# Feed-forward weight preparation: order of work, PSUM banks and semaphore counts across the engines

A Trainium2 kernel in raw Bass, reviewed for correctness before it was run.

## The reference

~~~python
import numpy as np
import jax
import jax.numpy as jnp
def _softmax(x, axis=-1):
    return jax.nn.softmax(x, axis=axis)
def _gelu(x):
    return jax.nn.gelu(x, approximate=True)
def _silu(x):
    return jax.nn.silu(x)
def _sigmoid(x):
    return jax.nn.sigmoid(x)
def _layernorm(x, axis=-1, eps=1e-05):
    m = jnp.mean(x, axis=axis, keepdims=True)
    v = jnp.var(x, axis=axis, keepdims=True)
    return (x - m) / jnp.sqrt(v + eps)
def _scatter_add(tgt, idx, src, axis=0):
    return tgt.at[idx].add(src)
def _segment_sum(src, seg, n):
    return jax.ops.segment_sum(src, seg, n)
kernel_name = 'mk_hybrid_d1_jaxref_r4_88188e'
def setup_inputs(seed: int=0):
    np.random.seed(seed)
    _w = jnp.asarray
    def _L0_attn_a_setup():
        import jax, jax.numpy as jnp
        import numpy as np
        EPS = 1e-05
        key = jax.random.key(seed)
        ks = jax.random.split(key, 16)
        B, T, D = (8, 512, 256)
        Hh, KD, VD, LR, GLR = (4, 128, 256, 32, 64)
        s = 0.02
        w = lambda k, shape: jax.random.normal(k, shape, jnp.float32) * s
        return {'hidden_states': jax.random.normal(ks[0], (B, T, D), jnp.float32), 'mu_x': w(ks[1], (D,)), 'W_x1': w(ks[2], (5 * LR, D)), 'W_x2': w(ks[3], (D, 5 * LR)), 'x_bias': jnp.zeros((5, D), jnp.float32), 'W_r': w(ks[4], (KD, D)), 'W_k': w(ks[5], (KD, D)), 'W_v': w(ks[6], (VD, D)), 'W_g': w(ks[7], (VD, D)), 'A_w': w(ks[8], (GLR, D)), 'B_w': w(ks[9], (KD, GLR)), 'b_w': jnp.zeros((KD,), jnp.float32), 'bonus': w(ks[10], (Hh, KD // Hh)), 'gn_weight': jnp.ones((VD,), jnp.float32), 'gn_bias': jnp.zeros((VD,), jnp.float32), 'W_o': w(ks[11], (D, VD))}
    _L0_attn_a_in = _L0_attn_a_setup()
    def _L0_attn_b_setup():
        import jax, jax.numpy as jnp
        import numpy as np
        import math
        def _alibi_slopes(n_heads):
            def pow2(n):
                start = 2 ** (-2 ** (-(math.log2(n) - 3)))
                return [start ** i for i in range(n)]
            if math.log2(n_heads).is_integer():
                slopes = pow2(n_heads)
            else:
                closest = 2 ** math.floor(math.log2(n_heads))
                slopes = pow2(closest) + _alibi_slopes(2 * closest).tolist()[0::2][:n_heads - closest]
            return np.asarray(slopes, dtype=np.float32)
        key = jax.random.key(seed)
        ks = jax.random.split(key, 4)
        B, L, D = (2, 512, 256)
        s = 1.0 / math.sqrt(D)
        return {'x': jax.random.normal(ks[0], (B, L, D), jnp.float32), 'Wqkv': jax.random.normal(ks[1], (D, 3 * D), jnp.float32) * s, 'bqkv': jnp.zeros((3 * D,), jnp.float32), 'Wout': jax.random.normal(ks[2], (D, D), jnp.float32) * s, 'bout': jnp.zeros((D,), jnp.float32)}
    _L0_attn_b_in = _L0_attn_b_setup()
    def _L0_ffn_setup():
        import jax, jax.numpy as jnp
        import numpy as np
        def _bitlinear(x, w_latent):
            scale = jax.lax.stop_gradient(jnp.clip(jnp.mean(jnp.abs(w_latent), axis=1, keepdims=True), 1e-05, None))
            tern = jnp.clip(jnp.round(w_latent / scale), -1.0, 1.0)
            w = w_latent + jax.lax.stop_gradient(tern - w_latent)
            return x @ (w * scale).T
        key = jax.random.key(seed)
        ks = jax.random.split(key, 6)
        dim, hidden, rank = (256, 1024, 16)
        B, S = (4, 1024)
        x = jax.random.normal(ks[0], (B, S, dim), dtype=jnp.float32)
        w_fc = 0.02 * jax.random.normal(ks[1], (hidden, dim), dtype=jnp.float32)
        w_proj = 0.02 * jax.random.normal(ks[2], (dim, hidden), dtype=jnp.float32)
        u = 0.02 * jax.random.normal(ks[3], (hidden, rank), dtype=jnp.float32)
        v = 0.02 * jax.random.normal(ks[4], (rank, dim), dtype=jnp.float32)
        fast_b = jax.random.normal(ks[5], (rank, rank), dtype=jnp.float32)
        gate = jnp.float32(0.05)
        return {'x': x, 'fast_b': fast_b, 'w_fc': w_fc, 'w_proj': w_proj, 'u': u, 'v': v, 'gate': gate}
    _L0_ffn_in = _L0_ffn_setup()
    _d = {'L0_attn_a_hidden_states': _L0_attn_a_in['hidden_states'], 'L0_attn_a_mu_x': _L0_attn_a_in['mu_x'], 'L0_attn_a_W_x1': _L0_attn_a_in['W_x1'], 'L0_attn_a_W_x2': _L0_attn_a_in['W_x2'], 'L0_attn_a_x_bias': _L0_attn_a_in['x_bias'], 'L0_attn_a_W_r': _L0_attn_a_in['W_r'], 'L0_attn_a_W_k': _L0_attn_a_in['W_k'], 'L0_attn_a_W_v': _L0_attn_a_in['W_v'], 'L0_attn_a_W_g': _L0_attn_a_in['W_g'], 'L0_attn_a_A_w': _L0_attn_a_in['A_w'], 'L0_attn_a_B_w': _L0_attn_a_in['B_w'], 'L0_attn_a_b_w': _L0_attn_a_in['b_w'], 'L0_attn_a_bonus': _L0_attn_a_in['bonus'], 'L0_attn_a_gn_weight': _L0_attn_a_in['gn_weight'], 'L0_attn_a_gn_bias': _L0_attn_a_in['gn_bias'], 'L0_attn_a_W_o': _L0_attn_a_in['W_o'], 'L0_attn_b_Wqkv': _L0_attn_b_in['Wqkv'], 'L0_attn_b_bqkv': _L0_attn_b_in['bqkv'], 'L0_attn_b_Wout': _L0_attn_b_in['Wout'], 'L0_attn_b_bout': _L0_attn_b_in['bout'], 'L0_ffn_fast_b': _L0_ffn_in['fast_b'], 'L0_ffn_w_fc': _L0_ffn_in['w_fc'], 'L0_ffn_w_proj': _L0_ffn_in['w_proj'], 'L0_ffn_u': _L0_ffn_in['u'], 'L0_ffn_v': _L0_ffn_in['v'], 'L0_ffn_gate': _L0_ffn_in['gate']}
    _x0 = _d['L0_attn_a_hidden_states']
    _d['L0_attn_a_hidden_states'] = jax.random.normal(jax.random.fold_in(jax.random.key(seed), 1), (8, 1024, 256), dtype=_x0.dtype)
    del _x0
    return _d
def reference(L0_attn_a_hidden_states, L0_attn_a_mu_x, L0_attn_a_W_x1, L0_attn_a_W_x2, L0_attn_a_x_bias, L0_attn_a_W_r, L0_attn_a_W_k, L0_attn_a_W_v, L0_attn_a_W_g, L0_attn_a_A_w, L0_attn_a_B_w, L0_attn_a_b_w, L0_attn_a_bonus, L0_attn_a_gn_weight, L0_attn_a_gn_bias, L0_attn_a_W_o, L0_attn_b_Wqkv, L0_attn_b_bqkv, L0_attn_b_Wout, L0_attn_b_bout, L0_ffn_fast_b, L0_ffn_w_fc, L0_ffn_w_proj, L0_ffn_u, L0_ffn_v, L0_ffn_gate):
    def _L0_attn_a_ref(hidden_states, mu_x, W_x1, W_x2, x_bias, W_r, W_k, W_v, W_g, A_w, B_w, b_w, bonus, gn_weight, gn_bias, W_o):
        import jax, jax.numpy as jnp
        import numpy as np
        EPS = 1e-05
        B, T, D = hidden_states.shape
        Hh = bonus.shape[0]
        x = hidden_states
        shifted = jnp.pad(x, ((0, 0), (1, 0), (0, 0)))[:, :T]
        delta = shifted - x
        lr = W_x1.shape[0] // 5
        z = jnp.tanh((x + delta * mu_x) @ W_x1.T).reshape(B, T, 5, lr)
        mus = jnp.einsum('blnr,dnr->blnd', z, W_x2.reshape(D, 5, lr)) + x_bias
        r_mu, w_mu, k_mu, v_mu, g_mu = (mus[:, :, i] for i in range(5))
        r = (x + delta * r_mu) @ W_r.T
        w = jnp.tanh((x + delta * w_mu) @ A_w.T) @ B_w.T + b_w
        k = (x + delta * k_mu) @ W_k.T
        v = (x + delta * v_mu) @ W_v.T
        g = (x + delta * g_mu) @ W_g.T
        K = W_r.shape[0] // Hh
        V = W_v.shape[0] // Hh
        r = r.reshape(B, T, Hh, K)
        k = k.reshape(B, T, Hh, K)
        w = -jnp.exp(w.reshape(B, T, Hh, K))
        v = v.reshape(B, T, Hh, V)
        u = bonus
        def step(S, inp):
            q_t, k_t, v_t, w_t = inp
            kv = k_t[..., :, None] * v_t[..., None, :]
            o_t = jnp.einsum('bhk,bhkv->bhv', q_t, S + u[None, :, :, None] * kv)
            S = jnp.exp(w_t)[..., None] * S + kv
            return (S, o_t)
        S0 = jnp.zeros((B, Hh, K, V), dtype=x.dtype)
        xs = (jnp.swapaxes(r, 0, 1), jnp.swapaxes(k, 0, 1), jnp.swapaxes(v, 0, 1), jnp.swapaxes(w, 0, 1))
        _, o = jax.lax.scan(step, S0, xs)
        o = jnp.swapaxes(o, 0, 1)
        mean = o.mean(-1, keepdims=True)
        var = o.var(-1, keepdims=True)
        o = (o - mean) / jnp.sqrt(var + EPS)
        o = o.reshape(B, T, Hh * V) * gn_weight + gn_bias
        o = o * jax.nn.silu(g)
        return o @ W_o.T
    def _L0_attn_b_ref(x, Wqkv, bqkv, Wout, bout):
        import jax, jax.numpy as jnp
        import numpy as np
        import math
        def _alibi_slopes(n_heads):
            def pow2(n):
                start = 2 ** (-2 ** (-(math.log2(n) - 3)))
                return [start ** i for i in range(n)]
            if math.log2(n_heads).is_integer():
                slopes = pow2(n_heads)
            else:
                closest = 2 ** math.floor(math.log2(n_heads))
                slopes = pow2(closest) + _alibi_slopes(2 * closest).tolist()[0::2][:n_heads - closest]
            return np.asarray(slopes, dtype=np.float32)
        n_heads = 16
        B, L, D = x.shape
        head_dim = D // n_heads
        qkv = (x @ Wqkv + bqkv).reshape(B, L, 3, n_heads, head_dim)
        q, k, v = (qkv[:, :, 0], qkv[:, :, 1], qkv[:, :, 2])
        scores = jnp.einsum('bqhd,bkhd->bhqk', q, k) / math.sqrt(head_dim)
        pos = jnp.arange(L)
        bias = -jnp.abs(pos[None, :] - pos[:, None]).astype(jnp.float32)
        slopes = jnp.asarray(_alibi_slopes(n_heads))
        scores = scores + slopes[None, :, None, None] * bias[None, None]
        probs = jax.nn.softmax(scores, axis=-1)
        out = jnp.einsum('bhqk,bkhd->bqhd', probs, v).reshape(B, L, D)
        return out @ Wout + bout
    def _L0_ffn_ref(x, fast_b, w_fc, w_proj, u, v, gate):
        import jax, jax.numpy as jnp
        import numpy as np
        def _bitlinear(x, w_latent):
            scale = jax.lax.stop_gradient(jnp.clip(jnp.mean(jnp.abs(w_latent), axis=1, keepdims=True), 1e-05, None))
            tern = jnp.clip(jnp.round(w_latent / scale), -1.0, 1.0)
            w = w_latent + jax.lax.stop_gradient(tern - w_latent)
            return x @ (w * scale).T
        h = _bitlinear(x, w_fc) + gate * (x @ v.T @ fast_b.T @ u.T)
        r = jnp.maximum(h, 0.0)
        return _bitlinear(r * r, w_proj)
    x = L0_attn_a_hidden_states
    x = x + _L0_attn_a_ref(_layernorm(x, axis=-1), L0_attn_a_mu_x, L0_attn_a_W_x1, L0_attn_a_W_x2, L0_attn_a_x_bias, L0_attn_a_W_r, L0_attn_a_W_k, L0_attn_a_W_v, L0_attn_a_W_g, L0_attn_a_A_w, L0_attn_a_B_w, L0_attn_a_b_w, L0_attn_a_bonus, L0_attn_a_gn_weight, L0_attn_a_gn_bias, L0_attn_a_W_o)
    x = x + _L0_ffn_ref(_layernorm(x, axis=-1), L0_ffn_fast_b, L0_ffn_w_fc, L0_ffn_w_proj, L0_ffn_u, L0_ffn_v, L0_ffn_gate)
    x = x + _L0_attn_b_ref(_layernorm(x, axis=-1), L0_attn_b_Wqkv, L0_attn_b_bqkv, L0_attn_b_Wout, L0_attn_b_bout)
    x = x + _L0_ffn_ref(_layernorm(x, axis=-1), L0_ffn_fast_b, L0_ffn_w_fc, L0_ffn_w_proj, L0_ffn_u, L0_ffn_v, L0_ffn_gate)
    return x
_drawn_inputs = setup_inputs
def setup_inputs(seed=0):
    import zlib
    import numpy as np
    out = dict(_drawn_inputs(seed))
    spreads = {'L0_attn_a_x_bias': (0.0, 0.379),
     'L0_attn_a_b_w': (0.0, 0.8),
     'L0_attn_a_gn_weight': (1.0, 0.6),
     'L0_attn_a_gn_bias': (0.0, 0.8),
     'L0_attn_b_bqkv': (0.0, 0.28),
     'L0_attn_b_bout': (0.0, 0.1)}
    factors = {'L0_attn_a_mu_x': 8.0,
     'L0_attn_a_W_x1': 7.776,
     'L0_attn_a_W_x2': 7.727,
     'L0_attn_a_A_w': 8.0,
     'L0_attn_a_B_w': 8.0,
     'L0_attn_a_bonus': 8.0,
     'L0_ffn_fast_b': 8.0,
     'L0_ffn_u': 8.0,
     'L0_ffn_v': 8.0}
    for name, (base, spread) in spreads.items():
        noise = np.random.default_rng([zlib.crc32(name.encode()), seed]).standard_normal(out[name].shape)
        drawn = base * np.exp(spread * noise) if base else spread * noise
        out[name] = jnp.asarray(drawn.astype(out[name].dtype))
    for name, factor in factors.items():
        out[name] = (out[name] * factor).astype(out[name].dtype)
    return out
~~~

## The kernel before

This version passed the check below.

Parts that the change does not touch are left out, as marked.

~~~python
import math
from contextlib import ExitStack
import numpy as np
from concourse import mybir
from concourse.bass import AP
F32 = mybir.dt.float32
BF16 = mybir.dt.bfloat16
F32R = mybir.dt.float32r
I32 = mybir.dt.int32
ALU = mybir.AluOpType
ACT = mybir.ActivationFunctionType
AX = mybir.AxisListType
P = 128
BATCH, SEQ, DIM = 8, 1024, 256
KT = DIM // P
TOKENS = BATCH * SEQ
BANK = 512
CHUNK = BANK
CT = CHUNK // P
CHUNKS = TOKENS // CHUNK
EPS = 1e-5
LOWEST = -3.0e38
HEADS_A, KD, VD, LOWRANK, GATERANK, MIXES = 4, 128, 256, 32, 64, 5
HK, HV = KD // HEADS_A, VD // HEADS_A
SUB = 32
BLOCK = 64
NEARBY = 6
LEVEL = [0] + [BLOCK + l * BLOCK // 2 for l in range(NEARBY)]
LEVELS_ADDED = NEARBY - 1
TREE = 7
HIDDEN, RANK = 1024, 16
HT = HIDDEN // P
HEADS, HD, GROUP = 16, 16, 4
GROUPS = HEADS // GROUP
QB = SEQ // P
HALVES = SEQ // BANK
MAIN = 3 * HD
BIASROWS = 2 * QB - 2
SHIFTROW = MAIN + BIASROWS
STACK = SHIFTROW + 2
ROWGROUPS = P // STACK
# ... lines 42 to 45 left out
def constants():
# ... lines 47 to 74 left out
    c["c_unit"] = np.tile(np.eye(STACK), (ROWGROUPS, 1))
# ... lines 76 to 105 left out
def recurrent_mixer(nc, banks, x_in, x_out, d):
    with nc.cleanup_on_exit(), ExitStack() as ctx:
        sb = lambda n, s, dt=F32: ctx.enter_context(nc.sbuf_tensor("a_" + n, s, dt))
        sem = lambda n: nc.alloc_semaphore("a_" + n)
        X_BUFS = 5
# ... lines 111 to 178 left out
        ORDER = (1, 0, 2, 3, 4)
        MIXED = ((0, 0), (1, 0), (0, 1), (1, 1), (2, 0), (3, 0), (2, 1), (3, 1), (4, 0), (4, 1))
        SCALED = [max(i for i, (j, _) in enumerate(MIXED) if j == mix) + 1 for mix in range(MIXES)]
        FIRSTS, WEIGHTS = 4, 6 + 1 + 6 + 4 + 2 * KT
        Z_ROWS = (P, 2 * LOWRANK)
        TURNS = range(-3, CHUNKS + 3)
# ... lines 185 to 197 left out
        def tensor(pe):
# ... lines 199 to 206 left out
            def low_rank(c, m):
# ... lines 208 to 211 left out
                pe.matmul(b[0:rows, :], w_x1[:, 0, m * P:m * P + rows], mixed_x[:, 0, :], start=True, stop=False)
                pe.matmul(b[0:rows, :], w_x1[:, 1, m * P:m * P + rows], mixed_x[:, 1, :], start=False, stop=True).then_inc(z_ready, 1)
            def mix_in(c, first):
                z = zs[c % 2]
                if c == 0 and first == 0:
                    pe.wait_ge(weights_in, 16 * WEIGHTS)
                    pe.wait_ge(readied, 1)
                pe.wait_ge(z_made, 2 * c + 2)
                for i in (first, first + 1):
# ... lines 221 to 226 left out
                    pe.matmul(b, w_x2[rows, n, kt * P:(kt + 1) * P], z[rows, n * LOWRANK // P, :],
                              start=True, stop=True, tile_position=(rows.start, 0)).then_inc(mu_ready, 1)
            def project(c, w, j, name, used_up, ready, rows=P):
                b, (used, n) = ring.take((name, c), used_up)
                pe.wait_ge(used, n)
                pe.wait_ge(*mixed(c, j))
                pe.matmul(b[0:rows, :], w[:, 0, :], mix(j)[:, 0, :], start=True, stop=False)
                pe.matmul(b[0:rows, :], w[:, 1, :], mix(j)[:, 1, :], start=False, stop=True).then_inc(ready, 1)
            def low(c):
                project(c, w_a, 0, "low", (low_made, c + 1), low_ready, GATERANK)
# ... lines 237 to 240 left out
            def decays(c):
                b, (used, n) = ring.take(("w", c), (decay_made, 2 * c + 1))
                pe.wait_ge(used, n)
                pe.wait_ge(low_made, c + 1)
                pe.matmul(b, w_b[:, :], gate_low[:, :], start=True, stop=True).then_inc(w_ready, 1)
            def values(c, h):
                b, (used, n) = ring.take(("v", c, h), (v_made, 2 * c + h + 1))
# ... lines 248 to 255 left out
            def gates(c, m):
# ... lines 257 to 259 left out
                pe.matmul(b, w_g[:, 0, m * P:(m + 1) * P], mix(4)[:, 0, :], start=True, stop=False)
                pe.matmul(b, w_g[:, 1, m * P:(m + 1) * P], mix(4)[:, 1, :], start=False, stop=True).then_inc(g_ready, 1)
            def pair_products(c, i):
                qs, ks = q_up[c % 2], k_up[c % 2]
# ... lines 264 to 270 left out
                for heads in ((0, 2), (1, 3)):
# ... lines 272 to 286 left out
                    if heads[0] == 0:
                        last.then_inc(half_multiplied, 1)
                        b, (used, n) = ring.take(("k", c, i), (k_tok_made, t + 1))
                        pe.wait_ge(used, n)
                        pe.transpose(b[:, 0:P], ks[TREE][:, tok:tok + P], ident[:, :]).then_inc(k_turned, 1)
                        pe.wait_ge(half_multiplied, t + 1)
                last.then_inc(multiplied, 1)
# ... lines 294 to 326 left out
            def project_out(c, i):
# ... lines 328 to 330 left out
                pe.matmul(b[:, 0:DIM], o_t[:, 0, i * P:(i + 1) * P], w_o[:, 0, :], start=True, stop=False)
                pe.matmul(b[:, 0:DIM], o_t[:, 1, i * P:(i + 1) * P], w_o[:, 1, :], start=False, stop=True).then_inc(y_ready, 1)
            pe.wait_ge(first_in, 16 * FIRSTS)
            pe.wait_ge(zeroed, 1)
# ... lines 335 to 369 left out
        def scalar(act):
# ... lines 371 to 374 left out
            def take_turned(c, kt):
# ... lines 376 to 379 left out
                if c >= 1:
                    act.wait_ge(carried, c)
                act.activation(xn_t[c % 2][:, kt, 1:], ring.at["xt", c, kt], ACT.Copy).then_inc(xt_made, 1)
            def take_low_rank(c, m):
                rows = Z_ROWS[m]
# ... lines 385 to 388 left out
            def low(c):
                if c == 0:
                    act.wait_ge(weights_in, 16 * WEIGHTS)
                    act.wait_ge(readied, 1)
                act.wait_ge(low_ready, c + 1)
# ... lines 394 to 403 left out
            def queries(c):
                act.wait_ge(r_ready, c + 1)
                used_up(c - 2)
                act.activation(q[c % 2][:, :], ring.at["r", c], ACT.Copy).then_inc(q_made, 1)
            def keys(c):
                act.wait_ge(k_ready, c + 1)
                used_up(c - 2)
                act.activation(k[c % 2][:, :], ring.at["k", c], ACT.Copy).then_inc(k_made, 1)
            def take_values(c, h):
                two = slice(2 * h, 2 * h + 2)
                act.wait_ge(v_ready, 2 * c + h + 1)
                used_up(c - 2)
                act.activation(v[c % 2][:, two, :], ring.at["v", c, h].rearrange("p (t n) -> p t n", t=2),
                               ACT.Copy).then_inc(v_made, 1)
            def take_gates(c, m):
                act.wait_ge(g_ready, 2 * c + m + 1)
# ... lines 420 to 422 left out
            def level(c, l):
# ... lines 424 to 433 left out
                act.activation(blocks(ks[l + 1][:, :])[:, :, 1, :], blocks(ks[l][:, :])[:, :, 1, :],
                               ACT.Copy).then_inc(tree_act, 1)
            def pair_products(c, i):
                t = CT * c + i
# ... lines 438 to 446 left out
                if t >= 2:
                    act.wait_ge(kv_ready, t - 1)
                act.activation(k_tok[t % 2][:, :], ring.at["k", c, i][:, 0:P], ACT.Copy).then_inc(k_tok_made, 1)
                for at in range(0, P, BLOCK):
                    rows = slice(at, at + BLOCK)
                    last = act.activation(weights[rows, :, rows], near[rows, :, :], ACT.Copy)
                last.then_inc(near_placed, 1)
            def output(c, i):
                act.wait_ge(o_ready, CT * c + i + 1)
                if c >= 2:
                    act.wait_ge(o_turned, 2 * (c - 1))
                act.activation(o_bufs[c % 2][:, i, :], ring.at["o", c, i][:, 0:VD], ACT.Copy).then_inc(o_made, 1)
            def squares(c):
                act.wait_ge(o_made, CT * (c + 1))
# ... lines 461 to 500 left out
        def vector(dve):
# ... lines 502 to 536 left out
            def mix_in(c, first):
                if c == 0 and first == 0:
                    dve.wait_ge(weights_in, 16 * WEIGHTS)
                    get_ready()
                for i in (first, first + 1):
# ... lines 542 to 664 left out
        def gpsimd(pool):
# ... lines 666 to 686 left out
            def level(c, l):
# ... lines 688 to 694 left out
                else:
                    if c == 0:
                        pool.wait_ge(weights_in, 16 * WEIGHTS)
                    pool.wait_ge(k_made, c + 1)
                    pool.wait_ge(decay_made, 2 * c + 2)
# ... lines 700 to 747 left out
        def sync(sp):
# ... lines 749 to 758 left out
            load(0)
            sp.dma_start(ident[:, :], d["c_ident"]).then_inc(first_in, 16)
            sp.dma_start(mu_x[:, :], d["mu_x"]).then_inc(first_in, 16)
            again = slice((MIXES - 1) * LOWRANK, MIXES * LOWRANK)
            sp.dma_start(w_x1[:, :, 0:MIXES * LOWRANK], tiled(d["W_x1"])).then_inc(first_in, 16)
            sp.dma_start(w_x1[:, :, MIXES * LOWRANK:], tiled(d["W_x1"][:, again])).then_inc(first_in, 16)
            for n in range(MIXES):
                r = n * LOWRANK % P
                sp.dma_start(w_x2[r:r + LOWRANK, n, :], d["W_x2"][n * LOWRANK:(n + 1) * LOWRANK, :]).then_inc(weights_in, 16)
            sp.dma_start(w_x2[LOWRANK:2 * LOWRANK, MIXES - 1, :], d["W_x2"][again, :]).then_inc(weights_in, 16)
            sp.dma_start(x_bias[:, :, :], d["x_bias"]).then_inc(weights_in, 16)
            for t, name in ((w_r, "W_r"), (w_k, "W_k"), (w_v, "W_v"), (w_g, "W_g"), (w_o, "W_o"), (w_a, "A_w")):
                sp.dma_start(t[:, :, :], tiled(d[name])).then_inc(weights_in, 16)
            sp.dma_start(w_b[:, :], d["B_w"]).then_inc(weights_in, 16)
            sp.dma_start(b_w[:, :], column(d["b_w"])).then_inc(weights_in, 16)
            sp.dma_start(bonus[:, :], column(d["bonus"].rearrange("h k -> (h k)"))).then_inc(weights_in, 16)
            sp.dma_start(mask[:, :], d["c_mask"]).then_inc(weights_in, 16)
            for kt in range(KT):
                sp.dma_start(gn_w[:, kt:kt + 1], column(d["gn_weight"][kt * P:(kt + 1) * P])).then_inc(weights_in, 16)
                sp.dma_start(gn_b[:, kt:kt + 1], column(d["gn_bias"][kt * P:(kt + 1) * P])).then_inc(weights_in, 16)
            for c in range(1, X_BUFS - 1):
                load(c)
# ... lines 781 to 791 left out
def feed_forward(nc, banks, x_in, x_out, d, tag, prepared):
    with nc.cleanup_on_exit(), ExitStack() as ctx:
        sb = lambda n, s, dt=F32: ctx.enter_context(nc.sbuf_tensor(f"{tag}_{n}", s, dt))
        sem = lambda n: nc.alloc_semaphore(f"{tag}_{n}")
        MAIN_ROWS, HI_ROWS, LO_ROWS = (0, 2 * RANK, 4 * RANK), (0, RANK, 2 * RANK), 4 * RANK
        ROWS = 5 * RANK
        X_BUFS = 5
# ... lines 799 to 838 left out
        if first_use:
# ... lines 840 to 843 left out
            low_product, low_copied, low_split = sem("low_product"), sem("low_copied"), sem("low_split")
            diagonal_made, row_ready, row_made = sem("diagonal_made"), sem("row_ready"), sem("row_made")
        NORMALIZE, UP, DOWN = 8, HT, 2 * CT
        normal, high, back = ([banks[:, i, :] for i in r] for r in (range(2), range(2, 5), range(5, 8)))
        WEIGHTS = 5
        FC_TURNS, PROJ_TURNS = HT, KT * HT // CT
# ... lines 850 to 856 left out
                             *([(NORMALIZE, normalize(c + 2), 1)] if c + 2 < CHUNKS else []))
        def ternary_turns():
            fc_part = [(m, m, 0, KT) for m in range(HT)]
            return fc_part, [(FC_TURNS + m * (HT // CT) + n, m, n * CT, CT) for m in range(KT) for n in range(HT // CT)]
        def tensor(pe):
            def prepare_weights():
                if not first_use:
                    pe.wait_ge(kept_moved, 16 * len(kept))
                    return
                def turn_ternary(turns, first_row):
                    for turn, m, at, count in turns:
                        b, s = banks[:, turn % 5, :], tern[(first_row + m) % 2]
                        pe.wait_ge(tern_made, first_row + m + 1)
                        if turn >= 5:
                            pe.wait_ge(tern_t_made, turn - 4)
                        for i in range(count):
                            last = pe.transpose(b[:, i * P:(i + 1) * P], s[:, (at + i) * P:(at + i + 1) * P], ident[:, :])
                        last.then_inc(tern_turned, 1)
                fc_part, proj_part = ternary_turns()
                pe.wait_ge(x_lo_made, KT)
                turn_ternary(fc_part, 0)
                pe.wait_ge(weights_in, 16 * WEIGHTS)
                pe.wait_ge(u_steps, 5)
                for m in range(HT):
                    if m >= 2:
                        pe.wait_ge(u_t_made, m - 1)
                    pe.transpose(banks[0:ROWS, 5 + m % 2, 0:P], u3[:, m, :], ident[:, :]).then_inc(u_turned, 1)
                for kt in range(KT):
                    if kt:
                        pe.wait_ge(low_copied, 1)
                    pe.matmul(banks[:, 7, 0:RANK], v[:, kt * P:(kt + 1) * P], fast_b[:, :],
                              start=True, stop=True).then_inc(low_product, 1)
                turn_ternary(proj_part, HT)
                for kt in range(KT):
                    pe.wait_ge(diagonal_made, kt + 1)
                    if kt:
                        pe.wait_ge(row_made, 1)
                    pe.matmul(banks[:, 7, 0:P], ones[:, :], diagonal[:, kt, :], start=True, stop=True).then_inc(row_ready, 1)
                pe.wait_ge(tern_t_made, FC_TURNS + PROJ_TURNS)
                pe.wait_ge(row_made, KT)
                pe.wait_ge(low_split, 2)
                pe.wait_ge(u_t_made, HT)
            def normalize(c):
                x_hi, x_lo = x_hi_bufs[c % 2], x_lo_bufs[c % 2]
                yield from steps(3)
                for kt in range(KT):
                    b = normal[(3 * c + kt) % 2]
                    chunk, part = divmod(3 * c + kt - 2, 3)
                    if chunk >= 0 and part == 2:
                        pe.wait_ge(low_made, chunk + 1)
                    elif chunk >= 0:
                        pe.wait_ge(x_lo_made, 2 * chunk + part + 1)
                    for i in range(CT):
                        if kt == 0:
                            pe.wait_ge(xn_made, CT * c + i + 1)
                        last = pe.transpose(b[:, i * P:(i + 1) * P], xn[i][:, kt * P:(kt + 1) * P], ident[:, :])
                    last.then_inc(xn_turned, 1)
                    yield
                if c == 0:
                    prepare_weights()
                yield
                b = normal[(3 * c + 2) % 2]
                pe.wait_ge(x_lo_made, 2 * c + 2)
                passes = [(kt, w, s) for kt in range(KT) for w, s in ((low_by_hi, x_hi), (low_by_lo, x_lo))]
                for n, (kt, w, s) in enumerate(passes):
                    last = pe.matmul(b[0:ROWS, :], w[:, kt, :], s[:, kt, :], start=n == 0, stop=n == len(passes) - 1)
                last.then_inc(low_ready, 1)
                yield from steps(2)
            def up(c):
                x_hi, x_lo, low = x_hi_bufs[c % 2], x_lo_bufs[c % 2], low_bufs[c % 2]
                for m in range(HT):
# ... lines 928 to 934 left out
                    if m == 0:
                        pe.wait_ge(low_made, c + 1)
                    pe.matmul(b, u3_t[:, cols], low[:, :], start=False, stop=True).then_inc(h_ready, 1)
                    yield
            def down(c):
# ... lines 940 to 944 left out
                        pe.wait_ge(y_scaled, use - 2)
                    for m in range(HT):
                        if i == 0:
                            pe.wait_ge(r_lo_made, HT * c + m + 1)
                        pe.matmul(b[:, 0:DIM], r_hi[par][:, m, i * P:(i + 1) * P], proj_t[:, m, :], start=m == 0, stop=False)
                        last = pe.matmul(b[:, 0:DIM], r_lo[par][:, m, i * P:(i + 1) * P], proj_t[:, m, :],
                                         start=False, stop=m == HT - 1)
                        if m == HT // 2:
                            yield
                    last.then_inc(y_ready, 1)
                    yield
            pe.wait_ge(ident_in, 16)
            schedule(down, up, normalize)
        def scalar(act):
            def prepare_weights():
                if not first_use:
                    act.wait_ge(kept_moved, 16 * len(kept))
                    return
                fc_part, proj_part = ternary_turns()
                for out_t, turns in ((fc_t, fc_part), (proj_t, proj_part)):
                    if out_t is proj_t:
                        for m in range(HT):
                            act.wait_ge(u_turned, m + 1)
                            act.activation(u3_t[:, m * P:(m + 1) * P], banks[0:ROWS, 5 + m % 2, 0:P], ACT.Copy).then_inc(u_t_made, 1)
                    for turn, m, at, count in turns:
                        act.wait_ge(tern_turned, turn + 1)
                        act.activation(out_t[:, at:at + count, m * P:(m + 1) * P],
                                       banks[:, turn % 5, 0:count * P].rearrange("p (i n) -> p i n", n=P),
                                       ACT.Copy).then_inc(tern_t_made, 1)
                for kt in range(KT):
                    act.wait_ge(row_ready, kt + 1)
                    act.activation(scale_row[:, kt * P:(kt + 1) * P], banks[:, 7, 0:P], ACT.Copy).then_inc(row_made, 1)
            def normalize(c):
                x_hi, low = x_hi_bufs[c % 2], low_bufs[c % 2]
                yield from steps(3)
                for kt in range(KT):
                    act.wait_ge(xn_turned, 2 * c + kt + 1)
                    if c >= 2:
                        act.wait_ge(h_ready, HT * (c - 1))
                    act.activation(x_hi[:, kt, :], normal[(3 * c + kt) % 2], ACT.Copy).then_inc(x_hi_made, 1)
                    yield
                if c == 0:
                    prepare_weights()
                yield
                act.wait_ge(low_ready, c + 1)
                if c >= 2:
                    act.wait_ge(h_ready, HT * (c - 1))
                act.activation(low[:, :], normal[(3 * c + 2) % 2][0:ROWS, :], ACT.Copy).then_inc(low_hi_made, 1)
                yield from steps(2)
            def up(c):
                for m in range(HT):
                    use = HT * c + m
                    act.wait_ge(h_ready, use + 1)
# ... lines 998 to 1009 left out
        def vector(dve):
            def prepare_weights():
# ... lines 1012 to 1014 left out
                def find_scales(w, rows, cols, scale, first_row, base):
                    these = slice(first_row, first_row + rows)
                    dve.tensor_reduce(scale[:, 0:rows], w[:, :, :], axis=AX.X, op=ALU.add,
                                      apply_absolute_value=True).then_inc(scales, 1)
                    dve.wait_ge(scales, base + 1)
                    dve.tensor_scalar(scale[:, 0:rows], scale[:, 0:rows], 1.0 / (cols * P), 1e-5, ALU.mult, ALU.max).then_inc(scales, 1)
# ... lines 1021 to 1023 left out
                    dve.wait_ge(scales, base + 3)
                def make_ternary(w, rows, cols, first_row, turned):
                    width = cols * P
                    for m in range(rows):
                        use = first_row + m
                        if use % 2:
                            if use >= 2:
                                dve.wait_ge(tern_made, use - 1)
                            dve.tensor_scalar(below[1][:, 0:width], w[:, m, :], lower[:, use:use + 1], None, ALU.is_lt).then_inc(below_made_here, 1)
                            dve.wait_ge(below_made_here, use // 2 + 1)
                        else:
                            dve.wait_ge(below_made, use // 2 + 1)
                        if use >= 2:
                            dve.wait_ge(tern_turned, turned(use - 2))
                        dve.scalar_tensor_tensor(out=tern[use % 2][:, 0:width], in0=w[:, m, :], scalar=upper[:, use:use + 1],
                                                 in1=below[use % 2][:, 0:width], op0=ALU.is_gt, op1=ALU.subtract).then_inc(tern_made, 1)
                turned = lambda use: use + 1 if use < HT else FC_TURNS + (use - HT + 1) * (HT // CT)
                dve.wait_ge(fc_in, 16)
                find_scales(fc, HT, KT, scale_fc, 0, 0)
                make_ternary(fc, HT, KT, 0, turned)
                dve.wait_ge(weights_in, 16 * WEIGHTS)
                find_scales(proj, KT, HT, scale_proj, HT, 3)
                dve.reciprocal(gate_fc[:, :], scale_fc[:, :]).then_inc(u_steps, 1)
                dve.wait_ge(u_steps, 1)
                dve.tensor_scalar(gate_fc[:, :], gate_fc[:, :], gate[:, 0:1], None, ALU.mult).then_inc(u_steps, 1)
                dve.wait_ge(u_steps, 2)
                dve.tensor_tensor(u[:, :, :], u[:, :, :], spread(gate_fc[:, :], RANK), ALU.mult).then_inc(u_steps, 1)
                dve.wait_ge(u_steps, 3)
                dve.tensor_copy(u_hi[:, :, :], u[:, :, :]).then_inc(u_steps, 1)
                dve.wait_ge(u_steps, 4)
                dve.wait_ge(cleared, 1)
                for at in HI_ROWS:
                    dve.tensor_copy(u3[:, :, at:at + RANK], u_hi[:, :, :].bitcast(F32))
                dve.tensor_tensor(u3[:, :, LO_ROWS:LO_ROWS + RANK], u[:, :, :], u_hi[:, :, :].bitcast(F32), ALU.subtract).then_inc(u_steps, 1)
                for kt in range(KT):
                    dve.wait_ge(low_product, kt + 1)
                    dve.tensor_copy(low_in[:, kt, :], banks[:, 7, 0:RANK]).then_inc(low_copied, 1)
                dve.wait_ge(low_copied, KT)
                for at in MAIN_ROWS:
                    dve.tensor_copy(low_by_hi[:, :, at:at + RANK], low_in[:, :, :])
                    last = dve.tensor_copy(low_by_lo[:, :, at:at + RANK], low_in[:, :, :])
                last.then_inc(low_split, 1)
                dve.wait_ge(low_split, 1)
                dve.tensor_tensor(low_by_hi[:, :, RANK:2 * RANK], low_in[:, :, :], low_by_hi[:, :, 0:RANK].bitcast(F32),
                                  ALU.subtract).then_inc(low_split, 1)
                make_ternary(proj, KT, HT, HT, turned)
                for kt in range(KT):
                    dve.tensor_scalar(diagonal[:, kt, :], ident[:, :], scale_proj[:, kt:kt + 1], None, ALU.mult).then_inc(diagonal_made, 1)
                dve.wait_ge(row_made, KT)
            def take_moments(c):
                x = xs[c % X_BUFS]
                dve.wait_ge(x_in_sem[c % X_BUFS], 16 * (c // X_BUFS + 1))
                if c:
                    dve.wait_ge(xn_made, CT * c)
                for i in range(CT):
                    last = dve.bn_stats(stats[:, i, :], x[:, i, :])
                last.then_inc(stats_made, 1)
                dve.wait_ge(stats_made, c + 1)
                for i in range(CT):
                    last = dve.bn_aggr(mean_var[:, i, :], stats[:, i, :])
                last.then_inc(moments, 1)
            def normalize(c):
                x, x_hi, x_lo, low = xs[c % X_BUFS], x_hi_bufs[c % 2], x_lo_bufs[c % 2], low_bufs[c % 2]
                if c == 0:
                    take_moments(c)
                yield
                dve.wait_ge(norm_scale, c + 1)
                if c:
                    dve.wait_ge(xn_turned, 2 * c)
                for i in range(CT):
# ... lines 1094 to 1125 left out
            def down(c):
                for i in range(CT):
# ... lines 1128 to 1130 left out
                    if use >= 2:
                        dve.wait_ge(y_added, use - 1)
                    dve.tensor_tensor(scaled_out[use % 2][:, :], back[use % 3][:, 0:DIM], scale_row[:, :], ALU.mult).then_inc(y_scaled, 1)
                    yield
            schedule(down, up, normalize)
        def gpsimd(pool):
# ... lines 1137 to 1176 left out
            if first_use:
                pool.memset(ones[:, :], 1.0)
                pool.memset(low_by_hi[:, :, :].bitcast(F32), 0.0)
                pool.memset(low_by_lo[:, :, :].bitcast(F32), 0.0)
                pool.memset(u3[:, :, :], 0.0).then_inc(cleared, 1)
            pool.wait_ge(set_up, 1)
            schedule(down, up, normalize)
        def sync(sp):
            def load(c):
                if c < CHUNKS:
                    i = c % X_BUFS
                    if c >= X_BUFS:
                        sp.wait_ge(x_out_sem[i], 16 * (c // X_BUFS))
                    sp.dma_start(xs[i][:, :, :], token_tiles(x_in)[:, c * CT:(c + 1) * CT, :]).then_inc(x_in_sem[i], 16)
            def store(c):
                sp.wait_ge(y_added, CT * (c + 1))
                i = c % X_BUFS
                sp.dma_start(token_tiles(x_out)[:, c * CT:(c + 1) * CT, :], xs[i][:, :, :]).then_inc(x_out_sem[i], 16)
            load(0)
            sp.dma_start(ident[:, :], d["c_ident"]).then_inc(ident_in, 16)
            if first_use:
                sp.dma_start(fc[:, :, :], d["w_fc"].rearrange("(m p) n -> p m n", p=P)).then_inc(fc_in, 16)
                sp.dma_start(proj[:, :, :], d["w_proj"].rearrange("(m p) n -> p m n", p=P)).then_inc(weights_in, 16)
                sp.dma_start(u[:, :, :], d["u"].rearrange("(m p) n -> p m n", p=P)).then_inc(weights_in, 16)
                sp.dma_start(v[:, :], d["v"]).then_inc(weights_in, 16)
                sp.dma_start(fast_b[:, :], d["fast_b"]).then_inc(weights_in, 16)
                sp.dma_start(gate[:, :], d["gate"].to_broadcast([P, 1])).then_inc(weights_in, 16)
                for c in range(1, X_BUFS - 1):
                    load(c)
                sp.wait_ge(tern_t_made, FC_TURNS + PROJ_TURNS)
                sp.wait_ge(u_t_made, HT)
                sp.wait_ge(low_split, 2)
                sp.wait_ge(row_made, KT)
                for name, t in kept.items():
                    prepared[name] = nc.dram_tensor(f"ffn_{name}", t.shape, t.dtype, kind="Internal").ap()
                    sp.dma_start(words(prepared[name]), words(t[:])).then_inc(kept_moved, 16)
            else:
                for name, t in kept.items():
                    sp.dma_start(words(t[:]), words(prepared[name])).then_inc(kept_moved, 16)
                for c in range(1, X_BUFS - 1):
                    load(c)
            for c in range(CHUNKS):
                load(c + X_BUFS - 1)
                store(c)
            for i in range(X_BUFS):
                sp.wait_ge(x_out_sem[i], 16 * len(range(i, CHUNKS, X_BUFS)))
            sp.wait_ge(kept_moved, 16 * len(kept))
        with nc.Block() as block:
            block.tensor(tensor)
            block.scalar(scalar)
            block.vector(vector)
            block.gpsimd(gpsimd)
            block.sync(sync)
def attention(nc, banks, x_in, x_out, d):
    with nc.cleanup_on_exit(), ExitStack() as ctx:
        sb = lambda n, s, dt=F32: ctx.enter_context(nc.sbuf_tensor("b_" + n, s, dt))
        sem = lambda n: nc.alloc_semaphore("b_" + n)
        GW = GROUP * HD
        VW = HD + 1
        SLOT = P // GROUP
        SETS, X_BUFS = 3, 2
        ALL = BATCH * GROUPS
        PAIRS = GROUP // ROWGROUPS
        PARTS = P // STACK
        WIDTH = BANK // 2
        ident, unit = sb("ident", [P, P]), sb("unit", [P, STACK], BF16)
        NEAR = 2 * ROWGROUPS
        NEAR_BLOCKS = 6 * NEAR + 1
# ... lines 1245 to 1268 left out
        P_BUFS = 6
# ... lines 1270 to 1277 left out
        shift_dram = [nc.dram_tensor(f"b_shift_dram{i}", (2, GROUP, SEQ), F32R, kind="Internal").ap() for i in range(2)]
        k_bias = nc.dram_tensor("b_k_bias", (HEADS, BIASROWS, SEQ), F32R, kind="Internal").ap()
# ... lines 1280 to 1303 left out
        QK_WEIGHTS, OUT_WEIGHTS, TABLES = GROUPS + 2, KT + 2, 2 * ROWGROUPS + 2
        misc = Ring([banks[:, i, :] for i in (5, 6, 7)], (cleared, 1))
        STEPS, STACKS, VALUES, NORMALIZE = GROUP * HALVES * QB, 2, QB, 1 + QB
        LEAD, TURN = 16, 2
# ... lines 1308 to 1393 left out
        def tensor(pe):
# ... lines 1395 to 1422 left out
            def bias_of_values():
# ... lines 1424 to 1427 left out
                pe.matmul(m[:, 0:DIM], b_v_wide[:, 0, :], raw_out[:, 0, :], start=True, stop=False)
                pe.matmul(m[:, 0:DIM], b_v_wide[:, 1, :], raw_out[:, 1, :], start=False, stop=True).then_inc(bias_ready, 1)
            def make_values(b):
                x = x_his[b % 2], x_los[b % 2]
# ... lines 1432 to 1453 left out
            def find_maxima():
                pe.wait_ge(tables_cast, 16 * TABLES)
                for g, turn, pair, qb, half, rg in row_turns():
                    if g and turn == TURN:
# ... lines 1458 to 1460 left out
                        pe.transpose(m[0:2 * GROUP * QB, 0:P], row_max[:, :, :].rearrange("p a n -> p (a n)"),
                                     ident[:, :]).then_inc(max_turned, 1)
                    if g < ALL:
                        first, slot = place(g, pair + rg * PAIRS)
# ... lines 1465 to 1469 left out
                        pe.matmul(m, q_stack[rows, slot, qb * P:(qb + 1) * P], k_stack[rows, slot, half * BANK:(half + 1) * BANK],
                                  start=True, stop=True, tile_position=(first, 0)).then_inc(row_scores, 1)
                        yield
                        yield
# ... lines 1474 to 1543 left out
        def scalar(act):
            def normalize(b):
                x_hi = x_his[b % 2]
                yield
                for i in range(0, QB, 2):
# ... lines 1549 to 1553 left out
                    act.activation(x_hi[:, :, i * P:(i + 2) * P], misc.at["xn", b, i].rearrange("p (k n) -> p k n", k=KT),
                                   ACT.Copy).then_inc(x_hi_made, 1)
                    yield
            def make_values(b):
                v = vs[b % 2]
                for i in range(QB):
                    act.wait_ge(v_ready, QB * b + i + 1)
                    if b >= 2:
                        act.wait_ge(weighed, 2 * HALVES * QB * GROUPS * (b - 1))
                    act.activation(v[:, i, :, 0:HD], by_head(misc.at["v", b, i][:, 0:DIM]), ACT.Copy).then_inc(v_made, 1)
                    yield
            def make_stacks(g):
# ... lines 1566 to 1587 left out
            def find_maxima():
                for g, turn, *_ in row_turns():
                    if g and turn == TURN + 1:
                        m = misc.at["turn", g - 1][0:2 * GROUP * QB, 0:P]
                        act.wait_ge(max_turned, g)
                        if g >= 2:
                            act.wait_ge(shift_made, g - 1)
                        act.activation(shift_full[:, :], m, ACT.Copy, scale=-1.0).then_inc(shift_copied, 1)
                    yield
            def weigh(t, use, kb, part):
                if kb == QB - 1 and part:
                    act.wait_ge(weighed, 2 * (t + 1))
                    if use:
                        act.wait_ge(pv_turned, use)
                    act.activation(pv[:, :], values, ACT.Copy).then_inc(pv_made, 1)
            def conclude(g, half):
                b, hg = divmod(g, GROUPS)
# ... lines 1605 to 1607 left out
                for i in range(QB + 1):
                    if i < QB:
# ... lines 1610 to 1613 left out
                        act.activation(att_hi[i % 2][:, :, :], misc.at["att", b, i][:, 0:DIM].rearrange("p (k n) -> p k n", k=KT),
                                       ACT.Copy).then_inc(att_hi_made, 1)
                        if i == 0:
                            continue
                    tile = QB * b + i - 1
                    act.wait_ge(y_ready, tile + 1)
                    if tile >= 2:
                        act.wait_ge(y_added, tile - 1)
                    act.activation(y[tile % 2][:, :], misc.at["y", b, i - 1][:, 0:DIM], ACT.Copy).then_inc(y_made, 1)
                    yield
            def attend(g, rows):
# ... lines 1625 to 1764 left out
        def gpsimd(pool):
# ... lines 1766 to 1771 left out
            def normalize(b):
# ... lines 1773 to 1784 left out
                for i in range(0, QB, 2):
                    turned = 4 * b + i // 2
                    if turned:
                        pool.wait_ge(xn_turned, turned)
                    for j in range(2 if b else 1):
                        pool.tensor_scalar(xn[j][:, :], x[:, i + j, :], minus_mean[:, i + j:i + j + 1], norm_rstd[:, i + j:i + j + 1],
# ... lines 1791 to 1873 left out
        def sync(sp):
# ... lines 1875 to 1944 left out
            follow, finish_tails = tails(weigh, conclude)
            sp.dma_start(ident[:, :], d["c_ident"]).then_inc(ident_in, 16)
            load(0)
            sp.dma_start(raw_qk[:, :, :], tiled(d["Wqkv"][:, 0:2 * DIM])).then_inc(qk_weights_in, 16)
# ... lines 1949 to 1968 left out
def build(nc, d, out):
    with ExitStack() as ctx:
        banks = ctx.enter_context(nc.psum_tensor("banks", [P, 8, BANK], F32))
        between = [nc.dram_tensor(f"x{i}", (BATCH, SEQ, DIM), F32, kind="Internal").ap() for i in range(3)]
# ... lines 1973 to 1977 left out
BY_PARTITION = ("mu_x", "x_bias")
GROUPED = ("Wqkv", "bqkv")
TRANSPOSED = ("W_x1", "W_x2", "W_r", "W_k", "W_v", "W_g", "A_w", "B_w", "W_o", "fast_b")
# ... lines 1981 to 1990 left out
def kernel(**inputs):
# ... lines 1992 to 1995 left out
    for name, a in list(inputs.items()) + list(constants().items()):
# ... lines 1997 to 1999 left out
        d[short] = nc.dram_tensor(short, a.shape, mybir.dt.from_np(a.dtype), kind="ExternalInput").ap()
    out = nc.dram_tensor("out", (BATCH, SEQ, DIM), F32, kind="ExternalOutput").ap()
# ... lines 2002 to 2004 left out
~~~

## The change

The one-time weight preparation of the first feed-forward is reordered so that engines wait less on one another. The output scale row is built early in bank 6 and leaves in one copy. The two low-rank products get separate columns of bank 7, and the eight transposes of `u3` are packed four to a bank in banks 5 and 6, so ScalarE makes two wide copies instead of eight narrow ones. VectorE makes the ternary projection rows before the `u3` split, so TensorE can transpose them sooner.

~~~diff
--- before.py
+++ after.py
@@ -874,29 +874,26 @@
                         last.then_inc(tern_turned, 1)
                 fc_part, proj_part = ternary_turns()
                 pe.wait_ge(x_lo_made, KT)
                 turn_ternary(fc_part, 0)
-                pe.wait_ge(weights_in, 16 * WEIGHTS)
-                pe.wait_ge(u_steps, 5)
-                for m in range(HT):
-                    if m >= 2:
-                        pe.wait_ge(u_t_made, m - 1)
-                    pe.transpose(banks[0:ROWS, 5 + m % 2, 0:P], u3[:, m, :], ident[:, :]).then_inc(u_turned, 1)
-                for kt in range(KT):
-                    if kt:
-                        pe.wait_ge(low_copied, 1)
-                    pe.matmul(banks[:, 7, 0:RANK], v[:, kt * P:(kt + 1) * P], fast_b[:, :],
-                              start=True, stop=True).then_inc(low_product, 1)
-                turn_ternary(proj_part, HT)
                 for kt in range(KT):
                     pe.wait_ge(diagonal_made, kt + 1)
-                    if kt:
-                        pe.wait_ge(row_made, 1)
-                    pe.matmul(banks[:, 7, 0:P], ones[:, :], diagonal[:, kt, :], start=True, stop=True).then_inc(row_ready, 1)
+                    last = pe.matmul(banks[:, 6, kt * P:(kt + 1) * P], ones[:, :], diagonal[:, kt, :], start=True, stop=True)
+                last.then_inc(row_ready, 1)
+                turn_ternary(proj_part, HT)
+                pe.wait_ge(weights_in, 16 * WEIGHTS)
+                for kt in range(KT):
+                    pe.matmul(banks[:, 7, kt * P:kt * P + RANK], v[:, kt * P:(kt + 1) * P], fast_b[:, :],
+                              start=True, stop=True).then_inc(low_product, 1)
+                pe.wait_ge(u_steps, 5)
+                pe.wait_ge(row_made, 1)
+                for half in range(2):
+                    for i in range(HT // 2):
+                        last = pe.transpose(banks[0:ROWS, 5 + half, i * P:(i + 1) * P], u3[:, half * HT // 2 + i, :], ident[:, :])
+                    last.then_inc(u_turned, 1)
                 pe.wait_ge(tern_t_made, FC_TURNS + PROJ_TURNS)
-                pe.wait_ge(row_made, KT)
                 pe.wait_ge(low_split, 2)
-                pe.wait_ge(u_t_made, HT)
+                pe.wait_ge(u_t_made, 2)
             def normalize(c):
                 x_hi, x_lo = x_hi_bufs[c % 2], x_lo_bufs[c % 2]
                 yield from steps(3)
                 for kt in range(KT):
@@ -962,19 +959,18 @@
                     return
                 fc_part, proj_part = ternary_turns()
                 for out_t, turns in ((fc_t, fc_part), (proj_t, proj_part)):
                     if out_t is proj_t:
-                        for m in range(HT):
-                            act.wait_ge(u_turned, m + 1)
-                            act.activation(u3_t[:, m * P:(m + 1) * P], banks[0:ROWS, 5 + m % 2, 0:P], ACT.Copy).then_inc(u_t_made, 1)
+                        act.wait_ge(row_ready, 1)
+                        act.activation(scale_row[:, :], banks[:, 6, 0:DIM], ACT.Copy).then_inc(row_made, 1)
                     for turn, m, at, count in turns:
                         act.wait_ge(tern_turned, turn + 1)
                         act.activation(out_t[:, at:at + count, m * P:(m + 1) * P],
                                        banks[:, turn % 5, 0:count * P].rearrange("p (i n) -> p i n", n=P),
                                        ACT.Copy).then_inc(tern_t_made, 1)
-                for kt in range(KT):
-                    act.wait_ge(row_ready, kt + 1)
-                    act.activation(scale_row[:, kt * P:(kt + 1) * P], banks[:, 7, 0:P], ACT.Copy).then_inc(row_made, 1)
+                for half in range(2):
+                    act.wait_ge(u_turned, half + 1)
+                    act.activation(u3_t[:, half * BANK:(half + 1) * BANK], banks[0:ROWS, 5 + half, :], ACT.Copy).then_inc(u_t_made, 1)
             def normalize(c):
                 x_hi, low = x_hi_bufs[c % 2], low_bufs[c % 2]
                 yield from steps(3)
                 for kt in range(KT):
@@ -1042,35 +1038,34 @@
                 find_scales(fc, HT, KT, scale_fc, 0, 0)
                 make_ternary(fc, HT, KT, 0, turned)
                 dve.wait_ge(weights_in, 16 * WEIGHTS)
                 find_scales(proj, KT, HT, scale_proj, HT, 3)
+                for kt in range(KT):
+                    dve.tensor_scalar(diagonal[:, kt, :], ident[:, :], scale_proj[:, kt:kt + 1], None, ALU.mult).then_inc(diagonal_made, 1)
                 dve.reciprocal(gate_fc[:, :], scale_fc[:, :]).then_inc(u_steps, 1)
                 dve.wait_ge(u_steps, 1)
                 dve.tensor_scalar(gate_fc[:, :], gate_fc[:, :], gate[:, 0:1], None, ALU.mult).then_inc(u_steps, 1)
                 dve.wait_ge(u_steps, 2)
                 dve.tensor_tensor(u[:, :, :], u[:, :, :], spread(gate_fc[:, :], RANK), ALU.mult).then_inc(u_steps, 1)
                 dve.wait_ge(u_steps, 3)
                 dve.tensor_copy(u_hi[:, :, :], u[:, :, :]).then_inc(u_steps, 1)
+                make_ternary(proj, KT, HT, HT, turned)
                 dve.wait_ge(u_steps, 4)
                 dve.wait_ge(cleared, 1)
                 for at in HI_ROWS:
                     dve.tensor_copy(u3[:, :, at:at + RANK], u_hi[:, :, :].bitcast(F32))
                 dve.tensor_tensor(u3[:, :, LO_ROWS:LO_ROWS + RANK], u[:, :, :], u_hi[:, :, :].bitcast(F32), ALU.subtract).then_inc(u_steps, 1)
                 for kt in range(KT):
-                    dve.wait_ge(low_product, kt + 1)
-                    dve.tensor_copy(low_in[:, kt, :], banks[:, 7, 0:RANK]).then_inc(low_copied, 1)
+                    dve.wait_ge(low_product, KT)
+                    dve.tensor_copy(low_in[:, kt, :], banks[:, 7, kt * P:kt * P + RANK]).then_inc(low_copied, 1)
                 dve.wait_ge(low_copied, KT)
                 for at in MAIN_ROWS:
                     dve.tensor_copy(low_by_hi[:, :, at:at + RANK], low_in[:, :, :])
                     last = dve.tensor_copy(low_by_lo[:, :, at:at + RANK], low_in[:, :, :])
                 last.then_inc(low_split, 1)
                 dve.wait_ge(low_split, 1)
                 dve.tensor_tensor(low_by_hi[:, :, RANK:2 * RANK], low_in[:, :, :], low_by_hi[:, :, 0:RANK].bitcast(F32),
                                   ALU.subtract).then_inc(low_split, 1)
-                make_ternary(proj, KT, HT, HT, turned)
-                for kt in range(KT):
-                    dve.tensor_scalar(diagonal[:, kt, :], ident[:, :], scale_proj[:, kt:kt + 1], None, ALU.mult).then_inc(diagonal_made, 1)
-                dve.wait_ge(row_made, KT)
             def take_moments(c):
                 x = xs[c % X_BUFS]
                 dve.wait_ge(x_in_sem[c % X_BUFS], 16 * (c // X_BUFS + 1))
                 if c:
@@ -1203,11 +1198,11 @@
                 sp.dma_start(gate[:, :], d["gate"].to_broadcast([P, 1])).then_inc(weights_in, 16)
                 for c in range(1, X_BUFS - 1):
                     load(c)
                 sp.wait_ge(tern_t_made, FC_TURNS + PROJ_TURNS)
-                sp.wait_ge(u_t_made, HT)
+                sp.wait_ge(u_t_made, 2)
                 sp.wait_ge(low_split, 2)
-                sp.wait_ge(row_made, KT)
+                sp.wait_ge(row_made, 1)
                 for name, t in kept.items():
                     prepared[name] = nc.dram_tensor(f"ffn_{name}", t.shape, t.dtype, kind="Internal").ap()
                     sp.dma_start(words(prepared[name]), words(t[:])).then_inc(kept_moved, 16)
             else:
~~~

## The check

The check is the build for the chip, then a run in the instruction-level simulator with its race detector on. The run must end, and the outputs must be finite and agree with the reference within bounds. The ways it can end:

A. it passes
B. a data race: two accesses to the same memory (SBUF, PSUM or DRAM) that nothing orders, a PSUM bank conflict among them
C. a semaphore race: a wait that different increments can meet, or an increment or clear that is not ordered with a wait and can change what the wait sees
D. deadlock or hang: instructions wait on each other for ever, whether the build finds the cycle, the simulator stops, or the run times out
E. NaN or inf turns up in an output or on the way
F. wrong values: finite, but they differ from the reference by more than the check allows
G. a read of memory that was never written or still holds another tile's data, or an access out of bounds
H. the build refuses the kernel: no space, an operand or instruction that the hardware rules do not allow, or a check of the builder such as low-precision accumulation
I. the chip stops the program with an error

## The review, before the run

Sizes: HT=8, KT=2, CT=4, FC_TURNS=8, PROJ_TURNS=4, ROWS=80.

**Least trusted: `ones` in the row matmul.**
- GpSimd fills `ones`, and its explicit signal is `cleared`. Previously TensorE reached the row matmul after `u_steps` 5, which VectorE raises only after `dve.wait_ge(cleared, 1)`.
- Now the row matmul waits only for `diagonal_made`, and VectorE makes `diagonal` before its wait on `cleared`.
- Another chain closes this. VectorE's even rows wait `below_made`. Neither VectorE nor ScalarE raises it in the code shown, so it comes from GpSimd's work inside `schedule`.
- The memsets precede `schedule` in GpSimd's program. A later GpSimd completion covers them, just as one `cleared` already covers four memsets. So memset, `below_made`, `tern_made`, diagonal and matmul are ordered.

**`scale_row` without `dve.wait_ge(row_made, KT)`.**
- VectorE reads it in `down`, on products that TensorE signals with `y_ready`.
- TensorE passes `pe.wait_ge(row_made, 1)` before the `u3` transposes, well before any `y_ready`. The order holds through TensorE.

**`ident` read by VectorE for `diagonal`.** `make_ternary(fc)` waits `tern_turned`, and TensorE raises that only after `pe.wait_ge(ident_in, 16)`. `scale_proj` is covered by `dve.wait_ge(scales, base + 3)`.

**Bank 6.**
- Two matmuls write columns 0:128 and 128:256, and `row_ready` rises on the second. ScalarE reads 0:256 after it.
- The second `start=True` clears written-bits in the bank but no data, and nothing accumulates there.
- The transposes overwrite the bank only after `row_made` 1. The next writer is `down`, after `u_t_made` 2.

**Bank 5.** The first half is written and `u_turned` 1 follows. ScalarE reads bank 5 while TensorE writes bank 6, so there is no collision.

**Bank 7.** Both products are issued back to back. VectorE waits `low_product` KT before either copy, so it never reads the bank under the second write. Columns 0:16 and 128:144 are exactly those written. `low_split` 2 protects the bank from `down`.

**Banks 0–4.** Turns 8–11 wait `tern_t_made` 4 to 7, which the eight fc copies supply. `tern_t_made` 12 still precedes the low-rank matmul and `up`.

**Deadlock trace.**
- VectorE's fc rows need only fc turns. `diagonal` needs `weights_in` and the proj scales.
- Proj rows 8 and 9 wait `tern_turned` 7 and 8, both from fc turns. Row 8 waits `below_made` 5, and row 9 waits its own `below_made_here` 5.
- VectorE raises `u_steps` 5 before it waits on `low_product`. TensorE issues `low_product` before it waits for `u_steps` 5. There is no cycle.
- ScalarE takes fc turns, the row, proj turns, then the halves. TensorE produces them in that order.

**Counts.** `row_ready` 1, `row_made` 1, `u_turned` 2 and `u_t_made` 2 match the waits in TensorE, ScalarE and `sync`. `low_product` is 2, `low_copied` 2, `u_steps` 5. Each semaphore has one incrementing engine, so no foreign increment can meet a wait.

**Tile reuse.** `tern[0]` for row 8 waits for turn 6, its last reader. `below[1]` for row 9 waits `tern_made` 8. `u_hi` and `u` are untouched by the proj rows placed between them and `u3`.

**Indices.** `half * HT // 2 + i` gives 0–3 and 4–7. Four 128-column transposes fill the 512-column bank, and `u3_t[:, half * BANK:(half + 1) * BANK]` matches. Partitions above 80 are not read.

**Uninitialised reads and numerics.** Every column read has been written. The operands and arithmetic are the same as before, and only order and packing change.

**Second use.** It returns early after `kept_moved`. The stores of `kept` wait for all producers.

The remaining doubt is the hidden GpSimd preparation and any hidden wait on the old counts of `row_made` or `u_t_made`. Nothing visible suggests one.

Chances: A 88%, B 4%, C 1%, D 3%, E 0.5%, F 1.5%, G 1%, H 0.5%, I 0.5%.

Forecast: A

## The result

The version passed the check. It also gave the right result on a Trainium2 chip.

## An earlier try

An earlier version of this change failed with a data race:

~~~text
PsumBankConflict: PSUM bank conflict (core 0): DVE READ(banks) and the earlier PE WRITE(banks) both use PSUM bank 7, partitions 0-31, and nothing orders them: the earlier instruction is PE instruction #5172 and engine DVE is only synchronized with PE instructions through #5171. Two engines may not access one 2048-byte PSUM bank within the same 32-partition quadrant at the same time, reads included and whether or not their bytes overlap (here partitions 0-127 on PE and 0-127 on DVE): the bank is one single-ported RAM per partition and the hardware does not arbitrate. On trn2 the NEFF runs to completion and NRT reports TRAINIUM_NC_ERROR_TYPE_PSUM_COLLISION (NRT_EXEC_COMPLETED_WITH_ERR, code 1004), a colliding read can return corrupted data and a colliding Activation or DVE write is mostly dropped; measured for every pairing of a PE write, an Activation read or write and a DVE read or write in one block, clean across quadrants and across banks. Order the two with a semaphore wait, or put them on different banks. (neuron-cc's scheduler fences such pairs, in a pass concourse does not run; Tile serializes the accesses to each PSUM bank.)
[cut]
~~~

From that version to this one:

~~~diff
--- before.py
+++ after.py
@@ -1049,19 +1049,19 @@
                 dve.wait_ge(u_steps, 3)
                 dve.tensor_copy(u_hi[:, :, :], u[:, :, :]).then_inc(u_steps, 1)
                 make_ternary(proj, KT, HT, HT, turned)
                 dve.wait_ge(u_steps, 4)
                 dve.wait_ge(cleared, 1)
                 for at in HI_ROWS:
                     dve.tensor_copy(u3[:, :, at:at + RANK], u_hi[:, :, :].bitcast(F32))
                 dve.tensor_tensor(u3[:, :, LO_ROWS:LO_ROWS + RANK], u[:, :, :], u_hi[:, :, :].bitcast(F32), ALU.subtract).then_inc(u_steps, 1)
                 for kt in range(KT):
-                    dve.wait_ge(low_product, kt + 1)
+                    dve.wait_ge(low_product, KT)
                     dve.tensor_copy(low_in[:, kt, :], banks[:, 7, kt * P:kt * P + RANK]).then_inc(low_copied, 1)
                 dve.wait_ge(low_copied, KT)
                 for at in MAIN_ROWS:
                     dve.tensor_copy(low_by_hi[:, :, at:at + RANK], low_in[:, :, :])
                     last = dve.tensor_copy(low_by_lo[:, :, at:at + RANK], low_in[:, :, :])
                 last.then_inc(low_split, 1)
                 dve.wait_ge(low_split, 1)
                 dve.tensor_tensor(low_by_hi[:, :, RANK:2 * RANK], low_in[:, :, :], low_by_hi[:, :, 0:RANK].bitcast(F32),
                                   ALU.subtract).then_inc(low_split, 1)
~~~

## Which parts matter

Each of these was run through the same check:

- the change without its part at lines 878 to 898 (from `pe.wait_ge(weights_in, 16 * WEIGHTS)`) of the kernel before: deadlocked ("DeadlockException: Deadlock detected! / simulate(): machine quiescent with 47 timeline(s) still parked — deadlock: /   core 0 I-12726: parked on DeviceAcquire { device: Engine { engine: PE, component: WAIT_STAGE }, role: OTHER, parts: DeviceParts { mask: 65535, mode: 0 } }")
- the change without its part at lines 974 to 1046 (from `for kt in range(KT):`) of the kernel before: deadlocked ("DeadlockException: Deadlock detected! / simulate(): machine quiescent with 35 timeline(s) still parked — deadlock: /   core 0 I-12722: parked on DeviceAcquire { device: Engine { engine: PE, component: WAIT_STAGE }, role: OTHER, parts: DeviceParts { mask: 65535, mode: 0 } }")
- the change without its part at lines 1069 to 1209 (from `make_ternary(proj, KT, HT, HT, turned)`) of the kernel before: failed with a data race ("RaceCondition: Single-core race (core 0) / READ(ffn1_below1) without proper synchronization with prior op WRITE(ffn1_below1) which is DVE instruction #1301, but this READ is only synchronized with DVE instructions through #1298. / Prior Instruction I-16089 : DVE TensorScalarPtr wait:S[ffn1_tern_made]>=8 out=[dt.float32@ffn1_below1_set:[[1024, 128], [1, 1024]]] in=[dt.float32@ffn1_proj_set+1024:[[2048, 128], [1, 1024]], dt.float32@ffn1_lower_set+9:[[10, 128], [1, 1]]] op0=AluOpType.is_lt reverse0=False op1=AluOpType.bypass reverse1=False apply_transpose=F")

## Why

**Bank 7 is the place that decides it.** In the kernel before, TensorE held its second product back with `pe.wait_ge(low_copied, 1)`. VectorE could then copy the first product after `low_product` 1. The change drops that TensorE wait and issues both products back to back, in columns 0:16 and 128:144 of one bank.

Separate columns do not separate the accesses. A TensorE write and a VectorE read may not share a bank and quadrant at the same time (the Trainium skill, "PSUM — Partial Sum Buffer"). The earlier try kept `dve.wait_ge(low_product, kt + 1)`, so the first copy could run under the second matmul. It failed with `PsumBankConflict` on bank 7. The only difference from that try to the passing version is `dve.wait_ge(low_product, KT)`: neither copy starts before both products are complete. After that, `pe.wait_ge(low_split, 2)` keeps `down` off the bank until VectorE has read it.

**TensorE and ScalarE must keep the same order.**
- TensorE now runs fc turns, row matmuls, proj turns, low products, `u3` transposes.
- ScalarE runs fc copies, row copy, proj copies, two half copies, so ScalarE waits for TensorE's work in the order in which TensorE issues it.
- The run with lines 878 to 898 restored deadlocked. In that mix TensorE's order is fc turns, `u3` transposes, low products, proj turns, row matmuls. ScalarE's order is fc copies, `act.wait_ge(row_ready, 1)`, then everything that raises `u_t_made`.
- Read from the code, TensorE stops at the transpose with `m` = 2, on `pe.wait_ge(u_t_made, m - 1)`, and ScalarE stops on `row_ready`. The tool text names PE's wait stage but not this line.

**`diagonal` must still be made.** The run without lines 974 to 1046 lost the early `diagonal`, while the late one stayed removed. It also lost ScalarE's two half copies and brought its late row copies back. No code then raises `diagonal_made`, and TensorE's `pe.wait_ge(diagonal_made, kt + 1)` cannot pass. That run also deadlocked. Because the mix leaves `diagonal` out altogether, it says nothing about the early position as such.

**The ternary rows use absolute counts.** The run without lines 1069 to 1209 called `make_ternary(proj, ...)` twice. For row 9, `dve.wait_ge(below_made_here, use // 2 + 1)` asks for 5, and the first call has already given that. The second call's read of `below[1]` was therefore not ordered after its own write. The race message fits: a write waiting for `tern_made` 8, at `lower` offset 9, is row 9. In the passing version the call is made once, and row 9's count of 5 is first reached by its own write.

**Bank 6 and `scale_row`.** Both row matmuls come before `row_ready` 1, and ScalarE copies 0:256 after it. `pe.wait_ge(row_made, 1)` keeps the later transposes out of the bank during that copy. It also stands before every `y_ready`, so VectorE's reads of `scale_row` in `down` follow the copy without the removed `dve.wait_ge(row_made, KT)`. Dropping the TensorE wait would leave ScalarE's read and TensorE's second-half transposes unordered on bank 6 (not run).

**Banks 0–4 and bank 5.** Proj turns 8 to 11 wait for `tern_t_made` 4 to 7, which the eight fc copies supply. ScalarE reads bank 5 while TensorE writes bank 6.

**Not settled.** The order of the `ones` memset before the row matmul runs through GpSimd lines that are left out. The race detector accepted it, but the runs do not show which increment carries it.

## On a chip

The version gave the right result on a Trainium2 chip, so the simulator pass is borne out for that run. The skill page on PSUM says that the hardware does not arbitrate bank collisions and that colliding reads mostly get wrong data, so the bank order has to come from the semaphore waits in the code and not from one good run.

## The review in hindsight

The review was right, and its bank 7 step is the one that counts: "VectorE waits `low_product` KT before either copy, so it never reads the bank under the second write." The earlier try failed at exactly that wait. The review reasoned there about the bank and not only about the columns, which is what the rule requires.

Its remark on order, "ScalarE takes fc turns, the row, proj turns, then the halves. TensorE produces them in that order", is what the first left-out run breaks.

It gave its least trust to `ones`. No run shows a fault there, and its chain depends on GpSimd lines it could not see, which it said.

One small looseness: "VectorE's fc rows need only fc turns" skips the even rows' wait on `below_made`, although the review names that wait elsewhere. It does not change the outcome.

## What to carry to other kernels

When a hand-over wait between two PSUM writes is removed because they now use different columns, check the reader's wait again: while both writes share a bank and quadrant with the read, it must cover the last of them. When work is reordered on one engine, write out the order of every engine that exchanges semaphores with it, since a half-applied reorder can deadlock. Where waits use absolute counts, make sure each piece of work is issued exactly once; a second call can find its counts already met.
